# A change to a kernel

A Trainium2 kernel in raw Bass. Each change is traced through the code before it is run; then its result is given, and at the end why.

## The inputs

The reference program's inputs, by name, type and shape:

~~~text
x: float32 [64, 64, 128]
ctx_1024: float32 [64, 64, 128]
g_xattn: float32 [1]
g_ffn: float32 [1]
L0_ffn_shared_w1: float32 [512, 128]
L0_ffn_shared_w2: float32 [128, 512]
L0_ffn_experts_w1: float32 [8, 512, 128]
L0_ffn_experts_w2: float32 [8, 128, 512]
L0_ffn_gate_w: float32 [8, 128]
~~~

## The kernel

This version passes the check below. Parts that the changes do not touch are left out, as marked.

~~~python
import concourse.bass as bass
from concourse import mybir
from contextlib import ExitStack
def flamingo_gated_moe(nc, xP, ctxT, g_both, sw1T, sw2T, w1T, w2T, gateT, outP):
    f32 = mybir.dt.float32
    bf16 = mybir.dt.bfloat16
    i32 = mybir.dt.int32
    u32 = mybir.dt.uint32
    ALU = mybir.AluOpType
    ACT = mybir.ActivationFunctionType
    AX = mybir.AxisListType.X
    ds = bass.ds
    P = 128
    S = 64
    D = 128
    T = xP.shape[1]
    H = sw1T.shape[1]
    E = w1T.shape[1] // H
    STRIP = gateT.shape[1]
    K = 2
    TILES = T // P
    HC = H // P
    G = 4
    GROUPS = TILES // G
    GW = G * D
    EPS = 1e-5
    PARTS = 2
    GB = 4
    GC = 6
    STAGES = 3
    STAGE_TILES = (K * GB * G, (GROUPS - GB) * G, (GROUPS - GB) * G)
    FIRST_TILES = STAGE_TILES[0] + STAGE_TILES[1]
    KINDS = 4
    SEGMENTS = KINDS * E
    USED = (K * T + E * (P - 1)) // P
    def whole_pairs(tiles):
        return -(-(tiles * P - E * (2 * P - 1)) // (2 * P))
    PAIRS = whole_pairs(FIRST_TILES)
    FULL = 2 * PAIRS
    EARLY = 2 * whole_pairs(STAGE_TILES[0])
    FIRST_DONE = FIRST_TILES + E - 1
    GC_DONE = FIRST_DONE + (GC - GB) * G
    SPARE = USED - K * TILES
    P_SHIFT = P.bit_length() - 1
    PADS = E + SPARE
    REGION = T + P
    RANKED = 8
    ID, TOP, AT = D, D + 1, D + 1 + RANKED
    ROW = AT + RANKED
    X_RING = 12
    W_RING = 8
    Y_RING = 12
    H_SLOTS = 6
    SET = 4
    X_SETS = 3
    T_AHEAD = 6
    COMBINE_AT = FIRST_DONE + 3
    POWERS2 = 4
    LAST = GROUPS - 1
    AHEAD_OF_BLOCKS = 6
    sets = [range(max(0, a), min(USED, a + SET)) for a in range(FULL % SET - SET, USED, SET)]
    SETS = len(sets)
    set_of = {b: s for s, blocks in enumerate(sets) for b in blocks}
    set_from = {blocks[0]: s for s, blocks in enumerate(sets)}
    WEIGHTS = PAIRS + USED - FULL
    def weights_of(b):
        return b // 2 if b < FULL else b - PAIRS
    def first_of(i):
        return 2 * i if i < PAIRS else i + PAIRS
    def last_with(b):
        return b | 1 if b < FULL else b
    UP_BANKS, Y_BANKS = ((1, 2), (1, 2, 5, 6)), ((3, 7), (3, 7, 4))
    def bank_of(b, banks):
        return banks[0][b % len(banks[0])] if b < EARLY else banks[1][(b - EARLY) % len(banks[1])]
    def earlier(b, banks):
        return max((a for a in range(b) if bank_of(a, banks) == bank_of(b, banks)), default=-1)
    def up_ahead(b):
        return 2 if b < EARLY else 3
    LOADS = ((0, 1), (1, 2), (2, 4), (4, 6), (6, 8))
    load_of = [next(i for i, (a, b) in enumerate(LOADS) if a <= g < b) for g in range(GROUPS)]
    stack = ExitStack()
    with stack:
        def sb(name, shape, dt=f32):
            return stack.enter_context(nc.sbuf_tensor(name, shape, dt))
        def sem(name):
            return stack.enter_context(nc.semaphore(name))
        x_dram = nc.dram_tensor("expert_rows", ((E + 1) * REGION, ROW), f32, kind="Internal").ap()
        y_dram = nc.dram_tensor("y_rows", (K * T + PADS * P, D), f32, kind="Internal").ap()
        y_by_token = [y_dram[k * T:(k + 1) * T, :].rearrange("(p c) d -> p (c d)", p=P) for k in range(K)]
        xres = sb("xres", [P, T])
        kT = sb("kT", [D, T])
        nT = sb("nT", [D, T])
        n = sb("n", [P, TILES, ROW])
        pad = sb("pad", [P, PADS, ROW])
        sw1 = sb("sw1", [D, H])
        sw2 = sb("sw2", [P, HC * D])
        w2 = sb("w2", [P, E * HC * D])
        w1_ring = sb("w1_ring", [D, W_RING, H])
        gT = sb("gT", [D, STRIP])
        strips = sb("strips", [P, P])
        ident = sb("ident", [P, P])
        mask = sb("mask", [P, P])
        ident4 = sb("ident4", [P, G, P], bf16)
        before = sb("before", [P, P], bf16)
        not_before = sb("not_before", [P, P], bf16)
        ones = sb("ones", [P, P], bf16)
        expert_row = sb("expert_row", [P, E], u32)
        region_row = sb("region_row", [P, SEGMENTS - E])
        region_share = sb("region_share", [P, PARTS, E, G], bf16)
        block_start = sb("block_start", [P, USED])
        expert_step = sb("expert_step", [P, SEGMENTS])
        ones_s = sb("ones_s", [P, SEGMENTS])
        tanh_g = sb("tanh_g", [P, 2])
        stats = sb("stats", [P, 2, 2, G, 6])
        mv = sb("mv", [P, GROUPS + 3, 2, G, 2])
        var_eps = sb("var_eps", [P, GROUPS + 3, 2, G])
        rstd = sb("rstd", [P, GROUPS + 3, 2, G])
        shift = sb("shift", [P, GROUPS + 3, 2, G])
        neg_mean = sb("neg_mean", [P, GROUPS + 3, 2, G])
        half_bits = sb("half_bits", [P, 2, 2, G], i32)
        square = sb("square", [P, 2, 2, G])
        minus_half = sb("minus_half", [P, G])
        warm = sb("warm", [P, 512], bf16)
        spacer = sb("spacer", [P, 100])
        unused = sb("unused", [P, 2])
        q = sb("q", [P, 2, GW])
        scores = sb("scores", [P, 2, GW])
        sT = sb("sT", [P, 2, HC, GW])
        pick = sb("pick", [P, GROUPS, G, K, E])
        tally = sb("tally", [P, G + PARTS * E * (G + 1)], bf16)
        so_far = tally[:, 0:PARTS * E * (G + 1)].rearrange("p (e t) -> p e t", t=G + 1)
        to_add = tally[:, G:].rearrange("p (e t) -> p e t", t=G + 1)
        restart = sb("restart", [P, PARTS * E, G + 1], bf16)
        placed = sb("placed", [P, G, K, E])
        slot = sb("slot", [P, TILES, K], i32)
        second_at = sb("second_at", [P, (GROUPS - GB) * G])
        offset_at = sb("offset_at", [P, (GROUPS - GB) * G, E])
        offset = sb("offset", [P, (GROUPS - GB) * G])
        count = sb("count", [P, PARTS * E])
        count_gc = sb("count_gc", [P, E])
        count_early = sb("count_early", [P, E])
        capped = sb("capped", [P, 1 + E])
        taken = sb("taken", [P, E])
        base = sb("base", [P, 1])
        until = sb("until", [P, SEGMENTS - E])
        rows_i = sb("rows_i", [P, SEGMENTS], i32)
        rows = sb("rows", [P, SEGMENTS])
        length = sb("length", [P, SEGMENTS])
        starts = sb("starts", [P, SEGMENTS + 1])
# ... lines 150 to 166 left out
        dest = sb("dest", [P, USED], i32)
        x_ring = sb("x_ring", [P, X_RING, ROW])
        xT = sb("xT", [D, X_SETS, SET * P])
        hT = sb("hT", [P, H_SLOTS, H])
        y = sb("y", [P, Y_RING, D])
        bank = [stack.enter_context(nc.psum_tensor(f"bank{i}", [P, 512], f32)) for i in range(8)]
        ps_q, ps_n = bank[1], bank[2]
        ps_s = [bank[0], bank[4], bank[7], bank[5], bank[0], bank[7], bank[0], bank[7]]
        COPIED = (4, 5)
# ... lines 176 to 182 left out
        ps_x = bank[0]
# ... lines 184 to 196 left out
        scores_done = sem("scores_done")
        scores_copied = sem("scores_copied")
# ... lines 199 to 210 left out
        n_done = sem("n_done")
# ... lines 212 to 245 left out
        y_loaded = [[sem(f"y_loaded{k}_{g}") for g in range(GROUPS)] for k in range(K)]
        last_y_loaded = [sem(f"last_y_loaded{half}") for half in range(2)]
        last_added = sem("last_added")
        half_done = sem("half_done")
        out_done = sem("out_done")
        stored = sem("stored")
        def at_least(eng, semaphore, value):
            if value > 0:
                eng.wait_ge(semaphore, value)
        def last_of(s):
            return sets[s][-1] + 1
        def stage_of(g, k):
            return 0 if g < GB else 1 + k
        def ps_up(b):
            return bank[bank_of(b, UP_BANKS)]
        def ps_y(b):
            return bank[bank_of(b, Y_BANKS)][:, 0:D]
        def group(g):
            return slice(g * GW, (g + 1) * GW)
        def tile(g, t):
            return slice(g * GW + t * D, g * GW + (t + 1) * D)
        def half_cols(half):
            return slice(half * GW // 2, (half + 1) * GW // 2)
        def last_cols(half):
            return slice(LAST * GW + half * GW // 2, LAST * GW + (half + 1) * GW // 2)
        def in_range(g):
            return 0 <= g < GROUPS
        def masked(g):
            return scores[:, g] if g < 2 else hT[:, g - 2]
        def scored_in_bank_of(g):
            return max((a for a in range(g) if ps_s[a] is ps_s[g]), default=None)
        def first(g):
            return g, 1
        def second(g):
            return g + 2, 0
        block = stack.enter_context(nc.Block())
        @block.sync
        def _(sp):
            def load_tokens(i):
                a, b = LOADS[i]
                sp.dma_start(xres[:, a * GW:b * GW], xP[:, a * GW:b * GW]).then_inc(x_in[i], 16)
            def load_context(i):
                a, b = LOADS[i]
                sp.dma_start(kT[:, a * GW:b * GW], ctxT[:, a * GW:b * GW]).then_inc(ctx_in[i], 16)
            load_tokens(0)
            load_tokens(1)
            load_context(2)
# ... lines 293 to 299 left out
            load_tokens(4)
            for half in range(2):
                cols = slice(half * E * H // 2, (half + 1) * E * H // 2)
                sp.dma_start(w2[:, cols], w2T[:, cols]).then_inc(w2_in, 16)
            sp.wait_ge(consts_ready, 3)
            sp.dma_start(x_dram[E * REGION:E * REGION + SPARE * P, :].rearrange("(i p) d -> p i d", p=P), pad[:, E:, :]).then_inc(padded_out, 16)
# ... lines 306 to 308 left out
            def fill_end(e):
                sp.reg_load(end_reg[e % 2], end_row[0:1, e:e + 1])
                at = sp.snap(end_reg[e % 2], min_val=e * REGION, max_val=e * REGION + T)
                sp.dma_start(x_dram[ds(at, P), :], pad[:, e, :]).then_inc(padded_out, 16)
            def load_w1(i):
                slot_w = i % W_RING
                b = first_of(i)
                if b in (0, EARLY, FULL):
                    sp.wait_ge(tables_done, (0, EARLY, FULL).index(b) + 1)
                sp.reg_load(weight_reg[i % 2], weight_at[0:1, b:b + 1])
                at = sp.snap(weight_reg[i % 2], min_val=0, max_val=(E - 1) * H)
                at_least(sp, up_psum, last_with(first_of(i - W_RING)) + 1 if i >= W_RING else 0)
                sp.dma_start(w1_ring[:, slot_w], w1T[:, ds(at, H)]).then_inc(w1_in[slot_w], 16)
            def load_x(s):
                at_least(sp, xT_psum, s - X_SETS + 1)
                at_least(sp, gap_done, s - X_SETS + 1)
                for i, b in enumerate(sets[s]):
                    j = s % X_SETS * SET + i
                    sp.reg_load(row_reg[i % 2], row_at[0:1, b:b + 1])
                    at = sp.snap(row_reg[i % 2], min_val=0, max_val=E * REGION + (SPARE - 1) * P)
                    sp.dma_start(x_ring[:, j], x_dram[ds(at, P), :]).then_inc(x_loaded[j], 16)
            def y_complete(until):
                for j in range(Y_RING):
                    sp.wait_ge(scattered[j], 16 * len(range(j, until, Y_RING)))
            def load_y(k, g):
                sp.dma_start(second_rows[g] if k else kT[:, group(g)], y_by_token[k][:, group(g)]).then_inc(y_loaded[k][g], 16)
            def store(g):
                sp.wait_ge(out_done, g + 1)
                sp.dma_start(outP[:, group(g)], xres[:, group(g)]).then_inc(stored, 16)
# ... lines 338 to 375 left out
            for g in range(GC, LAST):
                load_y(1, g)
            for g in range(GC, LAST):
                store(g)
            sp.wait_ge(last_added, 2)
            sp.dma_start(outP[:, last_cols(1)], xres[:, last_cols(1)]).then_inc(stored, 16)
            sp.wait_ge(stored, 16 * (GROUPS + 1))
        @block.gpsimd
        def _(pool):
            step = [0]
            def chained(instruction):
                step[0] += 1
                instruction.then_inc(pool_steps, 1)
                pool.wait_ge(pool_steps, step[0])
            chained(pool.memset(minus_half[:, :], -0.5))
            chained(pool.memset(ident[:, :], 0.0))
            chained(pool.affine_select(out=ident[:, :], in_=ident[:, :], compare_op=ALU.not_equal, fill=1.0,
                                       base=0, pattern=[[-1, P]], channel_multiplier=1))
            chained(pool.memset(ident4[:, :, :], 0.0))
            chained(pool.affine_select(out=ident4[:, :, :], in_=ident4[:, :, :], compare_op=ALU.not_equal, fill=1.0,
                                       base=0, pattern=[[0, G], [-1, P]], channel_multiplier=1))
            chained(pool.memset(mask[:, :], 1.0))
            chained(pool.affine_select(out=mask[:, :], in_=mask[:, :], compare_op=ALU.is_ge, fill=0.0,
                                       base=0, pattern=[[1, P]], channel_multiplier=-1))
            chained(pool.affine_select(out=mask[:, S:P], in_=mask[:, S:P], compare_op=ALU.is_ge, fill=0.0,
                                       base=-S, pattern=[[0, P - S]], channel_multiplier=1))
            pool.memset(unused[:, 0:1], 0.0).then_inc(consts_ready, 1)
            def norm(slot_kind, done):
                slot, kind = slot_kind
                chained(pool.tensor_tensor(rstd[:, slot, kind], var_eps[:, slot, kind], minus_half[:, :], ALU.pow))
                pool.tensor_tensor(shift[:, slot, kind], neg_mean[:, slot, kind], rstd[:, slot, kind], ALU.mult).then_inc(done, 1)
            def norm1(g):
                pool.wait_ge(stats1_done, g + 1)
                norm(first(g), shift1_done)
            def norm2(g):
                pool.wait_ge(stats2_done, g + 1)
                norm(second(g), shift2_done)
            def routing_constants():
                chained(pool.memset(before[:, :], 1.0))
                chained(pool.affine_select(out=before[:, :], in_=before[:, :], compare_op=ALU.is_gt, fill=0.0,
                                           base=0, pattern=[[1, P]], channel_multiplier=-1))
                chained(pool.memset(ones[:, :], 1.0))
                chained(pool.affine_select(out=not_before[:, :], in_=ones[:, :], compare_op=ALU.is_ge, fill=0.0,
                                           base=0, pattern=[[-1, P]], channel_multiplier=1))
                chained(pool.iota(n[:, :, ID], pattern=[[1, TILES]], base=0, channel_multiplier=TILES,
                                  allow_small_or_imprecise_dtypes=True))
                chained(pool.iota(expert_row[:, :], pattern=[[1, E]], base=0, channel_multiplier=0,
                                  allow_small_or_imprecise_dtypes=True))
                chained(pool.iota(region_share[:, :, :, :], pattern=[[0, PARTS], [REGION // P, E], [0, G]], base=0,
                                  channel_multiplier=0, allow_small_or_imprecise_dtypes=True))
                for h in range(KINDS - 1):
                    chained(pool.iota(region_row[:, h * E:(h + 1) * E], pattern=[[REGION, E]], base=0,
                                      channel_multiplier=0, allow_small_or_imprecise_dtypes=True))
                pool.memset(unused[:, 1:2], 0.0).then_inc(consts_ready, 1)
            def block_constants():
                chained(pool.iota(block_start[:, :], pattern=[[P, USED]], base=0, channel_multiplier=0,
                                  allow_small_or_imprecise_dtypes=True))
                pool.wait_ge(cleared, 1)
                chained(pool.iota(pad[:, :, ID], pattern=[[P, PADS]], base=K * T, channel_multiplier=1,
                                  allow_small_or_imprecise_dtypes=True))
                pool.memset(unused[:, 0:1], 0.0).then_inc(consts_ready, 1)
            def scatter_x(g, t, k):
                i = g * G + t
                pool.indirect_dma_start(out=x_dram[:, :],
                                        out_offset=bass.IndirectOffsetOnAxis(ap=slot[:, i, k:k + 1], axis=0),
                                        in_=n[:, i, :], in_offset=None).then_inc(x_scattered[stage_of(g, k)], 16)
            def pause():
                chained(pool.memset(spacer[:, :], 0.0))
# ... lines 444 to 462 left out
            def scatter_y(b):
                j = b % Y_RING
                pool.wait_ge(y_done, b + 1)
                pool.indirect_dma_start(out=y_dram[:, :],
                                        out_offset=bass.IndirectOffsetOnAxis(ap=dest[:, b:b + 1], axis=0),
                                        in_=y[:, j], in_offset=None).then_inc(scattered[j], 16)
# ... lines 469 to 479 left out
        def _(act):
            act.dma_start(kT[:, 0:GW], ctxT[:, 0:GW]).then_inc(ctx_in[0], 16)
            act.dma_start(kT[:, GW:2 * GW], ctxT[:, GW:2 * GW]).then_inc(ctx_in[1], 16)
            act.dma_start(tanh_g[:, :], g_both).then_inc(g_in, 16)
            act.dma_start(gT[:, :], gateT).then_inc(gT_in, 16)
            act.preload_act_table(ACT.Silu)
            def centre_and_scale(g, half):
                slot, kind = first(g)
                if g < GROUPS // 2:
                    act.wait_ge(shift1_done, g + 1)
                else:
                    act.wait_ge(pairs_done, g // 2 - 1)
                at_least(act, attn_psum, g - 1)
                for t in range(half * G // 2, (half + 1) * G // 2):
                    act.activation(q[:, g % 2, t * D:(t + 1) * D], xres[:, tile(g, t)], ACT.Identity,
                                   bias=shift[:, slot, kind, t:t + 1], scale=rstd[:, slot, kind, t:t + 1]).then_inc(q_done, 1)
            def normalise(g, half):
                slot, kind = second(g)
                if g < POWERS2:
                    act.wait_ge(shift2_done, g + 1)
                else:
                    act.wait_ge(pairs_done, g // 2)
                for t in range(half * G // 2, (half + 1) * G // 2):
                    act.activation(n[:, g * G + t, 0:D], xres[:, tile(g, t)], ACT.Identity,
                                   bias=shift[:, slot, kind, t:t + 1], scale=rstd[:, slot, kind, t:t + 1]).then_inc(n_done, 1)
            def copy_scores(g):
                act.wait_ge(s_psum, g + 1)
                act.activation(masked(g), ps_s[g][:, :], ACT.Copy).then_inc(scores_copied, 1)
            def evacuate_nT(g):
                act.wait_ge(nT_psum, g + 1)
                act.activation(nT[:, group(g)], ps_n[:, :], ACT.Copy).then_inc(nT_done, 1)
            def evacuate_strips(g):
                act.wait_ge(strips_psum, g + 1)
                at_least(act, logit_psum, g)
                act.activation(strips[:, :], ps_strips, ACT.Copy).then_inc(strips_done, 1)
            def shared_silu(i):
                g = i // HC
                act.wait_ge(sup_psum, i + 1)
                at_least(act, sdown_done, g - 1)
                act.activation(sT[:, g % 2, i % HC], ps_sup[i % 2][:, :], ACT.Silu).then_inc(sT_done, 1)
            def copy_shared(g):
                act.wait_ge(sdown_done, g + 1)
                act.activation(shared[:, group(g)], ps_so[g][:, :], ACT.Copy, scale=tanh_g[:, 1:2]).then_inc(shared_out, 1)
            def tanh_gates():
                act.wait_ge(g_in, 16)
                act.activation(tanh_g[:, :], tanh_g[:, :], ACT.Tanh).then_inc(tanh_done, 1)
                act.wait_ge(tanh_done, 1)
                act.activation(half_g[:, :], tanh_g[:, 1:2], ACT.Copy, scale=0.5).then_inc(tanh_done, 1)
                act.wait_ge(tanh_done, 2)
            centre_and_scale(0, 0)
# ... lines 530 to 613 left out
            def set_gates(s):
                act.wait_ge(gap_done, s + 1)
                cols = slice(sets[s][0], last_of(s))
                act.activation(tanh_gap[:, cols], gap[:, cols], ACT.Tanh, scale=0.5).then_inc(gate_done, 1)
                act.wait_ge(gate_done, 2 * s + 1)
                act.activation(gate[:, cols], tanh_gap[:, cols], ACT.Identity, bias=half_g[:, :], scale=half_g[:, :])\
                    .then_inc(gate_done, 1)
            def silu(b):
                act.wait_ge(up_psum, b + 1)
                at_least(act, y_psum, last_with(b - H_SLOTS) + 1 if b >= H_SLOTS else 0)
                act.activation(hT[:, b % H_SLOTS], ps_up(b)[:, :], ACT.Silu).then_inc(hT_done, 1)
            def evacuate_y(b):
                act.wait_ge(y_psum, b + 1)
                at_least(act, scattered[b % Y_RING], 16 * (b // Y_RING))
                act.wait_ge(gate_done, 2 * (set_of[b] + 1))
                act.activation(y[:, b % Y_RING], ps_y(b), ACT.Copy, scale=gate[:, b:b + 1]).then_inc(y_done, 1)
            silu(0)
            copy_shared(LAST - 1)
# ... lines 632 to 648 left out
        def _(dve):
            step = [0]
            def chained(instruction):
                step[0] += 1
                instruction.then_inc(route, 1)
                dve.wait_ge(route, step[0])
            def mean_variance(g, slot_kind, which, part_done):
                slot, kind = slot_kind
                for t in range(G):
                    dve.bn_stats(stats[:, which, g % 2, t, :], xres[:, tile(g, t)]).then_inc(part_done, 1)
                dve.wait_ge(part_done, G * (2 * g + 1))
                for t in range(G):
                    dve.bn_aggr(mv[:, slot, kind, t, :], stats[:, which, g % 2, t, :]).then_inc(part_done, 1)
                dve.wait_ge(part_done, G * (2 * g + 2))
            def for_power(slot_kind):
                slot, kind = slot_kind
                dve.tensor_scalar(neg_mean[:, slot, kind], mv[:, slot, kind, :, 0], -1.0, None, ALU.mult)
                return dve.tensor_scalar(var_eps[:, slot, kind], mv[:, slot, kind, :, 1], EPS, None, ALU.add)
            def statistics1(g):
                dve.wait_ge(x_in[load_of[g]], 16)
                mean_variance(g, first(g), 0, stats1_part)
                if g < GROUPS // 2:
                    for_power(first(g)).then_inc(stats1_done, 1)
            def norms(slots, kinds):
                out, var = rstd[:, slots, kinds], var_eps[:, slots, kinds]
                bits, sq = half_bits[:, :, kinds], square[:, :, kinds]
                chained(dve.tensor_scalar(var, mv[:, slots, kinds, :, 1], EPS, None, ALU.add))
                chained(dve.tensor_scalar(bits, var.bitcast(i32), 1, None, ALU.logical_shift_right))
                chained(dve.tensor_scalar(out.bitcast(i32), bits, -1.0, float(0x5f3759df), ALU.mult, ALU.add))
                for _ in range(3):
                    chained(dve.tensor_tensor(sq, out, out, ALU.mult))
                    chained(dve.scalar_tensor_tensor(out=sq, in0=sq, scalar=-0.5, in1=var, op0=ALU.mult, op1=ALU.mult))
                    chained(dve.scalar_tensor_tensor(out=out, in0=sq, scalar=1.5, in1=out, op0=ALU.add, op1=ALU.mult))
                return dve.scalar_tensor_tensor(out=shift[:, slots, kinds], in0=mv[:, slots, kinds, :, 0], scalar=-1.0,
                                                in1=out, op0=ALU.mult, op1=ALU.mult)
            def mask_scores(g):
                if g == 0:
                    dve.wait_ge(consts_ready, 1)
                if g in COPIED:
                    dve.wait_ge(scores_copied, COPIED.index(g) + 1)
                else:
                    dve.wait_ge(s_psum, g + 1)
                from_ = masked(g) if g in COPIED else ps_s[g][:, :]
                dve.tensor_tensor(masked(g).rearrange("p (t d) -> p t d", d=P), from_.rearrange("p (t d) -> p t d", d=P),
                                  mask[:, :].unsqueeze(1).to_broadcast([P, G, P]), ALU.mult).then_inc(scores_done, 1)
            def residual(g):
                if g == 0:
                    dve.wait_ge(tanh_done, 1)
                dve.wait_ge(attn_psum, g + 1)
                dve.scalar_tensor_tensor(out=xres[:, group(g)], in0=ps_q[:, :], scalar=tanh_g[:, 0:1],
                                         in1=xres[:, group(g)], op0=ALU.mult, op1=ALU.add).then_inc(x1_done, 1)
            def statistics2(g):
                dve.wait_ge(x1_done, g + 1)
                mean_variance(g, second(g), 1, stats2_part)
                if g < POWERS2:
                    for_power(second(g)).then_inc(stats2_done, 1)
            def add_shared(g):
                dve.wait_ge(shared_out, g + 1)
                dve.tensor_tensor(xres[:, group(g)], xres[:, group(g)], shared[:, group(g)], ALU.add).then_inc(shared_done, 1)
            def choose(g):
                tiles = slice(g * G, (g + 1) * G)
                if g == 0:
                    dve.wait_ge(consts_ready, 2)
# ... lines 712 to 719 left out
                chained(dve.tensor_tensor(pick[:, g],
                                          n[:, tiles, AT:AT + K].bitcast(u32).unsqueeze(3).to_broadcast([P, G, K, E]),
                                          expert_row[:, :].unsqueeze(1).unsqueeze(1).to_broadcast([P, G, K, E]),
                                          ALU.is_equal))
                apart = E if g < GB else PARTS * E
                if g < GB:
                    chained(dve.tensor_tensor(to_add[:, 0:E, 1:].rearrange("p e t -> p t e"), pick[:, g, :, 0], pick[:, g, :, 1],
                                              ALU.add))
                else:
                    chained(dve.tensor_copy(to_add[:, :, 1:].rearrange("p e t -> p t e"),
                                            pick[:, g].rearrange("p t k e -> p t (k e)")))
                dve.tensor_tensor_scan(so_far[:, 0:apart].rearrange("p e t -> p (e t)"),
                                       restart[:, 0:apart].rearrange("p e t -> p (e t)"),
                                       to_add[:, 0:apart].rearrange("p e t -> p (e t)"), 0.0, ALU.mult, ALU.add)\
                    .then_inc(so_far_done, 1)
            def place(g):
# ... lines 736 to 746 left out
                else:
                    dve.tensor_tensor(placed[:, :, :, :].rearrange("p t k e -> p t (k e)"),
                                      pick[:, g].rearrange("p t k e -> p t (k e)"), at, ALU.mult).then_inc(pos_read, 1)
                dve.wait_ge(pos_read, g + 1)
                if g < GB:
# ... lines 752 to 755 left out
            def count_rows():
                dve.wait_ge(count_psum, 1)
                dve.tensor_copy(count[:, :], ps_pos[:, 0:PARTS * E]).then_inc(count_read, 1)
                dve.wait_ge(count_read, 1)
            def place_second():
                chained(dve.tensor_tensor(offset_at[:, :, :], pick[:, GB:, :, 1, :].rearrange("p g t e -> p (g t) e"),
                                          count[:, 0:E].unsqueeze(1).to_broadcast([P, (GROUPS - GB) * G, E]), ALU.mult))
                chained(dve.tensor_reduce(offset[:, :], offset_at[:, :, :], AX, ALU.add))
                dve.tensor_tensor(slot[:, GB * G:, 1], second_at[:, :], offset[:, :], ALU.add).then_inc(slots_done, 1)
            def whole_blocks(segments, shift):
                chained(dve.tensor_scalar(rows_i[:, segments], rows_i[:, segments], shift, shift, ALU.logical_shift_right,
                                          ALU.logical_shift_left))
                chained(dve.tensor_copy(rows[:, segments], rows_i[:, segments]))
# ... lines 769 to 787 left out
            def tables_early():
                dve.wait_ge(consts_ready, 3)
                chained(dve.tensor_copy(rows_i[:, 0:E], count_early[:, :]))
                whole_blocks(slice(0, E), P_SHIFT + 1)
                chained(dve.tensor_scalar(gain[:, 0:E], rows[:, 0:E], -1.0, float(REGION), ALU.mult, ALU.add))
                chained(dve.tensor_tensor_scan(upto[:, 0:E], ones_s[:, 0:E], rows[:, 0:E], 0.0, ALU.mult, ALU.add))
                look_up(0, EARLY, E, None)
            def early_rows():
                chained(dve.tensor_scalar(capped[:, 1:], upto[:, 0:E], float(EARLY * P), None, ALU.min))
                chained(dve.tensor_tensor(taken[:, :], capped[:, 1:], capped[:, 0:E], ALU.subtract))
                chained(dve.tensor_scalar(base[:, :], taken[:, 0:1], -float(EARLY * P), None, ALU.add))
                chained(dve.tensor_tensor(starts[:, 0:E], region_row[:, 0:E], taken[:, :], ALU.add))
            def tables_full():
                chained(dve.tensor_copy(rows_i[:, 0:E], count[:, 0:E]))
                whole_blocks(slice(0, E), P_SHIFT + 1)
                chained(dve.tensor_tensor(length[:, 0:E], rows[:, 0:E], taken[:, :], ALU.subtract))
                chained(dve.tensor_tensor(gain[:, 0:E - 1], starts[:, 1:E], starts[:, 0:E - 1], ALU.subtract))
                chained(dve.tensor_tensor(gain[:, 0:E - 1], gain[:, 0:E - 1], length[:, 0:E - 1], ALU.subtract))
                chained(dve.tensor_tensor_scan(upto[:, 0:E], ones_s[:, 0:E], length[:, 0:E], float(EARLY * P), ALU.mult, ALU.add))
                look_up(EARLY, FULL, E, base[0:1, :])
            def region_ends():
                first, total = slice(0, E), slice(2 * E, 3 * E)
                chained(dve.tensor_copy(until[:, first], count[:, 0:E]))
                chained(dve.tensor_tensor(until[:, E:2 * E], count[:, 0:E], count_gc[:, :], ALU.add))
                chained(dve.tensor_tensor(until[:, total], count[:, 0:E], count[:, E:], ALU.add))
                dve.tensor_tensor(end_row[:, :], until[0:1, total], region_row[0:1, 0:E], ALU.add).then_inc(end_row_done, 1)
            def tables_rest():
                chained(dve.tensor_scalar(rows_i[:, E:], until[:, :], float(P - 1), None, ALU.add))
                whole_blocks(slice(E, SEGMENTS), P_SHIFT)
                chained(dve.tensor_tensor(length[:, E:], rows[:, E:], rows[:, 0:SEGMENTS - E], ALU.subtract))
                chained(dve.tensor_tensor(starts[:, E:SEGMENTS], region_row[:, :], rows[:, 0:SEGMENTS - E], ALU.add))
                chained(dve.tensor_tensor(gain[:, :], starts[:, 1:], starts[:, 0:SEGMENTS], ALU.subtract))
                chained(dve.tensor_tensor(gain[:, :], gain[:, :], length[:, :], ALU.subtract))
                chained(dve.tensor_tensor_scan(upto[:, :], ones_s[:, :], length[:, :], float(EARLY * P), ALU.mult, ALU.add))
                look_up(FULL, USED, SEGMENTS, base[0:1, :])
# ... lines 823 to 853 left out
            mask_scores(5)
            norms(slice(4, 6), slice(1, 2)).then_inc(pairs_done, 1)
            mask_scores(6)
            residual(3)
# ... lines 858 to 866 left out
            statistics1(7)
            norms(slice(6, 8), slice(0, 2)).then_inc(pairs_done, 1)
            choose(2)
            place(2)
# ... lines 871 to 876 left out
            choose(4)
            norms(slice(8, 10), slice(0, 1)).then_inc(pairs_done, 1)
            place(4)
            tables_early()
# ... lines 881 to 886 left out
            def evacuate_xT(s):
                blocks = len(sets[s])
                dve.wait_ge(xT_psum, s + 1)
                at_least(dve, up_psum, last_of(s - X_SETS) if s >= X_SETS else 0)
                dve.tensor_copy(xT[:, s % X_SETS, 0:blocks * P], ps_x[:, 0:blocks * P]).then_inc(xT_done, 1)
                cols = slice(sets[s][0], last_of(s))
                ring = slice(s % X_SETS * SET, s % X_SETS * SET + blocks)
# ... lines 894 to 897 left out
                chained(dve.tensor_scalar(side[:, cols], is_second[:, cols], -2.0, 1.0, ALU.mult, ALU.add))
                dve.tensor_tensor(gap[:, cols], side[:, cols], margin[:, cols], ALU.mult).then_inc(gap_done, 1)
            def add_first(g):
                dve.wait_ge(y_loaded[0][g], 16)
                dve.tensor_tensor(xres[:, group(g)], xres[:, group(g)], kT[:, group(g)], ALU.add).then_inc(half_done, 1)
            def add_second(g):
                dve.wait_ge(half_done, g + 1)
                dve.wait_ge(y_loaded[1][g], 16)
                dve.tensor_tensor(xres[:, group(g)], xres[:, group(g)], second_rows[g], ALU.add).then_inc(out_done, 1)
            count_rows()
            place_second()
            for b in range(-T_AHEAD, USED):
# ... lines 910 to 919 left out
                if COMBINE_AT + 3 <= b < COMBINE_AT + 3 + GB:
                    add_first(b - COMBINE_AT - 3)
                    add_second(b - COMBINE_AT - 3)
            def add_last_half(half):
                cols = last_cols(half)
                dve.wait_ge(last_y_loaded[half], 16)
                dve.wait_ge(half_done, GROUPS + half)
                dve.tensor_tensor(xres[:, cols], xres[:, cols], second_rows[LAST][:, half_cols(half)], ALU.add)\
                    .then_inc(half_done, 1)
            def add_last_shared(half):
                cols = last_cols(half)
                dve.wait_ge(half_done, GROUPS + 1 + half)
                dve.wait_ge(sdown_done, GROUPS + half)
                dve.scalar_tensor_tensor(out=xres[:, cols], in0=ps_last_so[half][:, half_cols(half)], scalar=tanh_g[:, 1:2],
                                         in1=xres[:, cols], op0=ALU.mult, op1=ALU.add).then_inc(last_added, 1)
            for g in range(GB, GROUPS):
                add_first(g)
            for g in range(GB, LAST):
                add_second(g)
            add_last_half(0)
            add_last_half(1)
            add_last_shared(0)
            add_last_shared(1)
        @block.tensor
        def _(pe):
            def score(g):
                pe.wait_ge(ctx_in[load_of[g]], 16)
                if g == 0:
                    pe.wait_ge(consts_ready, 1)
                if scored_in_bank_of(g) in COPIED:
                    pe.wait_ge(scores_copied, COPIED.index(scored_in_bank_of(g)) + 1)
                elif scored_in_bank_of(g) is not None:
                    pe.wait_ge(scores_done, scored_in_bank_of(g) + 1)
                pe.matmul(ps_s[g][:, :], ident4[:, 0], ident4[:, :, :].rearrange("p t d -> p (t d)"), start=True, stop=False,
                          skip_group_check=True)
                for t in range(G):
                    k_t = kT[:, tile(g, t)]
                    last = pe.matmul(ps_s[g][:, t * P:(t + 1) * P], k_t, k_t, start=False, stop=(t == G - 1),
                                     skip_group_check=True)
                last.then_inc(s_psum, 1)
            def apply_scores(g):
                pe.wait_ge(scores_done, g + 1)
                at_least(pe, x1_done, g)
                for t in range(G):
                    pe.wait_ge(q_done, G * g + t + 1)
                    cols = slice(t * P, (t + 1) * P)
                    last = pe.matmul(ps_q[:, cols], masked(g)[:, cols], q[:, g % 2, cols], start=True, stop=True)
                last.then_inc(attn_psum, 1)
            def transpose_n(g):
                at_least(pe, strips_done, g)
                for t in range(G):
                    pe.wait_ge(n_done, G * g + t + 1)
                    last = pe.transpose(ps_n[:, t * P:(t + 1) * P], n[:, g * G + t, 0:D], ident[:, :])
                last.then_inc(nT_psum, 1)
            def logit_strips(g):
                if g == 0:
                    pe.wait_ge(gT_in, 16)
                pe.wait_ge(nT_done, g + 1)
                for t in range(G):
                    last = pe.matmul(ps_strips[t * STRIP:(t + 1) * STRIP, :], gT[:, :], nT[:, tile(g, t)], start=True, stop=True)
                last.then_inc(strips_psum, 1)
            def logits(g):
                pe.wait_ge(strips_done, g + 1)
                at_least(pe, pos_read, g)
                pe.transpose(ps_logit, strips[:, :], ident[:, :]).then_inc(logit_psum, 1)
            def positions(g):
                if g == 0:
                    pe.wait_ge(consts_ready, 2)
                pe.wait_ge(so_far_done, g + 1)
                apart = E if g < GB else PARTS * E
                out = ps_pos[:, 0:apart * G].rearrange("p (e t) -> p e t", t=G)
                pe.matmul(out, before[:, :], so_far[:, 0:apart, 1:], start=True, stop=False)
                pe.matmul(out, not_before[:, :], so_far[:, 0:apart, 0:G], start=False, stop=False)
                share = region_share[:, :, :, :].rearrange("p a e t -> p (a e) t")[:, 0:apart]
                last = pe.matmul(out, ones[:, :], share, start=False, stop=True)
                if g == GB - 1:
                    last = pe.matmul(ps_early, ones[:, :], so_far[:, 0:E, G], start=True, stop=True)
                if g == GC - 1:
                    last = pe.matmul(ps_gc, ones[:, :], so_far[:, E:, G], start=True, stop=True)
                last.then_inc(pos_psum, 1)
            def counts():
                pe.wait_ge(pos_read, GROUPS)
                pe.matmul(ps_pos[:, 0:PARTS * E], ones[:, :], so_far[:, :, G], start=True, stop=True)\
                    .then_inc(count_psum, 1)
            def shared_up(i):
                if i == 0:
                    pe.wait_ge(sw_in, 32)
                    pe.wait_ge(scores_done, 4)
                pe.wait_ge(nT_done, i // HC + 1)
                at_least(pe, sT_done, i - 1)
                c = i % HC
                pe.matmul(ps_sup[i % 2][:, :], sw1[:, c * P:(c + 1) * P], nT[:, group(i // HC)],
                          start=True, stop=True).then_inc(sup_psum, 1)
            def shared_down(g, t):
                cols = slice(t * P, (t + 1) * P)
                pe.wait_ge(sT_done, HC * (g + 1))
                if (g, t) == (0, 0):
                    pe.wait_ge(scores_done, 2)
                if (g, t) == (1, 0):
                    pe.wait_ge(scores_done, 8)
                at_least(pe, shared_out, g - 1)
                for c in range(HC):
                    last = pe.matmul(ps_so[g][:, cols], sT[:, g % 2, c, cols], sw2[:, c * D:(c + 1) * D],
                                     start=(c == 0), stop=(c == HC - 1))
                if t == G - 1:
                    last.then_inc(sdown_done, 1)
            def keep_warm(times):
                for _ in range(times):
                    pe.matmul(ps_warm[:, :], warm[:, 0:P], warm[:, :], start=True, stop=True)
# ... lines 1029 to 1121 left out
            shared_down(5, 1)
            positions(6)
            logit_strips(7)
            shared_down(5, 2)
            shared_up(26)
            logits(7)
            shared_up(27)
            shared_down(5, 3)
            positions(7)
            counts()
            def transpose_rows(s):
                if s == 0:
                    pe.wait_ge(scores_done, GROUPS)
                at_least(pe, xT_done, s)
                for i, b in enumerate(sets[s]):
                    j = s % X_SETS * SET + i
                    earlier = sum(1 for r in range(s % X_SETS, s, X_SETS) if len(sets[r]) > i)
                    pe.wait_ge(x_loaded[j], 16 * (earlier + 1))
                    last = pe.transpose(ps_x[:, i * P:(i + 1) * P], x_ring[:, j, 0:D], ident[:, :])
                last.then_inc(xT_psum, 1)
            weight_reg = [pe.alloc_register(f"pe_weight{i}") for i in range(4)]
            def set_weights(b):
                pe.reg_load(weight_reg[b % 4], weight_at[0:1, b:b + 1])
            def up(b):
                s = set_of[b]
                w = weights_of(b)
                pe.wait_ge(xT_done, s + 1)
                pe.wait_ge(w1_in[w % W_RING], 16 * (w // W_RING + 1))
                if earlier(b, UP_BANKS) >= 0:
                    pe.wait_ge(hT_done, earlier(b, UP_BANKS) + 1)
                elif bank_of(b, UP_BANKS) == 1:
                    pe.wait_ge(x1_done, GROUPS)
                elif bank_of(b, UP_BANKS) == 2:
                    pe.wait_ge(nT_done, GROUPS)
                else:
                    pe.wait_ge(sT_done, HC * LAST)
                i = first_of(w) - sets[s][0]
                width = 2 * P if b < FULL else P
                for j in range(H // width):
                    c = (b % 2) * (HC // 2) + j if b < FULL else j
                    last = pe.matmul(ps_up(b)[:, j * width:(j + 1) * width],
                                     w1_ring[:, w % W_RING, c * P:(c + 1) * P],
                                     xT[:, s % X_SETS, i * P:i * P + width], start=True, stop=True)
                last.then_inc(up_psum, 1)
            def hidden(b, c):
                if b < FULL:
                    at = (c % (HC // 2)) * 2 * P + (b % 2) * P
                    return hT[:, (b - b % 2 + c // (HC // 2)) % H_SLOTS, at:at + P]
                return hT[:, b % H_SLOTS, c * P:(c + 1) * P]
            def down(b):
                at = pe.snap(weight_reg[b % 4], min_val=0, max_val=(E - 1) * H)
                pe.wait_ge(hT_done, last_with(b) + 1)
                if earlier(b, Y_BANKS) >= 0:
# ... lines 1175 to 1177 left out
                elif bank_of(b, Y_BANKS) == 7:
                    pe.wait_ge(shared_out, LAST - 1)
                else:
                    pe.wait_ge(shared_out, LAST)
                for c in range(HC):
                    last = pe.matmul(ps_y(b), hidden(b, c), w2[:, ds(at + c * D, D)],
                                     start=(c == 0), stop=(c == HC - 1))
                last.then_inc(y_psum, 1)
            pe.wait_ge(w2_in, 32)
            pe.wait_ge(tables_done, 1)
# ... lines 1188 to 1214 left out
            for t in range(G):
# ... lines 1216 to 1222 left out
                if t % (G // 2) == G // 2 - 1:
                    last.then_inc(sdown_done, 1)
def kernel(**inputs):
    import numpy as np
    import concourse.bacc as bacc
    from concourse.bass_utils import run_bass_kernel_spmd
    P = 128
    x = np.asarray(inputs["x"])
    B, S, D = x.shape
    T = B * S
    w1, w2 = np.asarray(inputs["L0_ffn_experts_w1"]), np.asarray(inputs["L0_ffn_experts_w2"])
    sw1, sw2 = np.asarray(inputs["L0_ffn_shared_w1"]), np.asarray(inputs["L0_ffn_shared_w2"])
    E, H, _ = w1.shape
# ... lines 1236 to 1247 left out
    for name, a in laid_out.items():
        a = np.ascontiguousarray(a)
        arrays[f"in_{name}"] = a
        args.append(nc.dram_tensor(f"in_{name}", a.shape, mybir.dt.from_np(a.dtype), kind="ExternalInput").ap())
    out = nc.dram_tensor("out", (P, T), mybir.dt.float32, kind="ExternalOutput").ap()
# ... lines 1253 to 1256 left out
~~~

## The check

Each version is built for the chip and then run in the instruction-level simulator with its race detector on. The run must end, and the outputs must be finite and agree with the reference within bounds. A version can fail by a data race, a semaphore race, a deadlock, NaN or inf, wrong values, a read of memory that it has not written, or a refusal by the build. The simulator fills memory that was never written with NaN and refuses most reads of bytes that still belong to an earlier tile.

## Change 1, to the kernel above

~~~diff
--- before.py
+++ after.py
@@ -965,11 +965,16 @@
                     cols = slice(t * P, (t + 1) * P)
                     last = pe.matmul(ps_q[:, cols], masked(g)[:, cols], q[:, g % 2, cols], start=True, stop=True)
                 last.then_inc(attn_psum, 1)
+            def transpose(out, rows):
+                for r in range(0, P, P // 4):
+                    part = slice(r, r + P // 4)
+                    last = pe.transpose(out[:, part], rows[part], ident[part, part])
+                return last
             def transpose_n(g):
                 at_least(pe, strips_done, g)
                 for t in range(G):
                     pe.wait_ge(n_done, G * g + t + 1)
-                    last = pe.transpose(ps_n[:, t * P:(t + 1) * P], n[:, g * G + t, 0:D], ident[:, :])
+                    last = transpose(ps_n[:, t * P:(t + 1) * P], n[:, g * G + t, 0:D])
                 last.then_inc(nT_psum, 1)
             def logit_strips(g):
                 if g == 0:
@@ -1137,7 +1142,7 @@
                     j = s % X_SETS * SET + i
                     earlier = sum(1 for r in range(s % X_SETS, s, X_SETS) if len(sets[r]) > i)
                     pe.wait_ge(x_loaded[j], 16 * (earlier + 1))
-                    last = pe.transpose(ps_x[:, i * P:(i + 1) * P], x_ring[:, j, 0:D], ident[:, :])
+                    last = transpose(ps_x[:, i * P:(i + 1) * P], x_ring[:, j, 0:D])
                 last.then_inc(xT_psum, 1)
             weight_reg = [pe.alloc_register(f"pe_weight{i}") for i in range(4)]
             def set_weights(b):
~~~

### Trace

1. Hunks in diff order.
 - Hunk 1a adds a helper `transpose(out, rows)` on the tensor queue: four `pe.transpose` calls, with `part` = 0:32, 32:64, 64:96, 96:128.
 - Hunk 1b makes `transpose_n` call it, touching `ps_n` (bank 2), `n`, `ident` and `nT_psum`.
 - Hunk 2 makes `transpose_rows` call it, touching `ps_x` (bank 0), `x_ring`, `ident` and `xT_psum`. No wait or increment moves.

2. Names and shapes. The helper is defined inside the tensor block ahead of both users, and `pe.transpose` remains an attribute lookup, so `logits` is unaffected. For g=0, t=0, r=0, `rows[part]` is `n[0:32, 0, 0:128]`, shape [32,128]. `ident[0:32, 0:32]` is [32,32] and `out[:, 0:32]` is [128,32]. With out = in.T @ identity, K=32, M=128, N=32, which agrees. At r=96, `ident[96:128, 96:128]` is the diagonal block, so it is an identity too, and starts on the same partition as `rows[96:128]`. Starts 0/32/64/96 are the legal row tile positions. Everything is f32.

3. Values and coverage. Row p of the tile goes to column p: part r fills columns r to r+31 on all 128 output partitions. Over t=0..3 the columns are 0:512 of bank 2, the same bytes as before. Taken singly, each piece gives the right transpose.

4. Who writes the operands. `n[:, g*G+t, 0:D]` comes from ScalarE's `normalise`, with `.then_inc(n_done, 1)`. The queue waits `pe.wait_ge(n_done, G * g + t + 1)`: 1 for the first tile, 18 for g=4, t=1, and 32 for g=7, t=3. That wait precedes all four pieces. `x_ring[:, j]` is covered by `pe.wait_ge(x_loaded[j], 16 * (earlier + 1))`. Writing `ident` is Pool's work before its first `consts_ready` increment; `score(0)` waits for 1 on this queue, and the call order of `score` and `transpose_n` is partly left out, but the operand's whole range was already read at this point. These reads are sound.

5. Does the one increment cover four pieces? `last` is the r=96 piece of the final tile, and `last.then_inc(nT_psum, 1)` still increments once per group. The tensor engine's matmuls start and complete in program order, so the reader `evacuate_nT` (`act.wait_ge(nT_psum, g + 1)`) sees all 16 pieces. The same holds for `xT_psum` and `evacuate_xT`. Reuse of bank 2 stays guarded by `at_least(pe, strips_done, g)`, and of bank 0 by `at_least(pe, xT_done, s)`. Semaphore counts are unchanged.

6. Are neighbouring pieces safe against each other in PSUM? Before, one K=128 transpose occupied every row group. Now r=0 uses row group 0, r=32 row group 1, r=64 row group 2, r=96 row group 3. The Trainium skill, on TensorE (packing small matmuls), says matmuls in distinct row groups run concurrently, with starts about 4 ns apart. Each piece writes [128,32] into `ps_n[:, part]`, so all four quadrants of bank 2.
 In-order completion does not separate them: r=32 starts while r=0 is still streaming its 32 columns and draining. Columns 0:32 and 32:64 are disjoint bytes but the same bank and quadrants.

7. Is that overlap permitted? The Trainium skill, on PSUM collisions, says different row tiles cannot access one bank at the same time, that software must synchronise them, and that two such TensorE writes into one bank × quadrant raise the collision error at 4 or more fp32 columns per matmul. Each piece here has 32 columns. Between the pieces the loop body is only `last = pe.transpose(out[:, part], rows[part], ident[part, part])`: no increment, no wait. Nothing orders r=0 against r=32 except queue order, which is not enough across row tiles.

8. Boundaries. From t=0's r=96 to t=1's r=0 the row groups differ again, in the same bank; only an `n_done` wait, possibly already met, stands between. In `transpose_rows`, set s=0 does the same into bank 0, with up to four blocks of four pieces each; a middle set and the last repeat it. Each call has the conflict, so the first `transpose_n(0)` already shows it.

9. Accumulate bits. Fp32 transposes overwrite and nothing accumulates in these banks during the pieces, so clearing bits costs nothing. The omitted lines of `evacuate_xT` do not bear on this.

10. Weighing. Shapes, values, operand waits and counts close. One fault remains: unordered PSUM writes from different row tiles into one bank, present at every call and first in `transpose_n(0)` on bank 2. The forecast is a PSUM bank conflict reported as a race; the remaining doubt is whether the detector treats pieces on one queue as ordered.

Verdict before the run: it fails with a data race (chance of passing: 23 in 100).

### Result

The version failed with a data race.

~~~text
PsumBankConflict: PSUM bank conflict (core 0): PE WRITE(bank2) and the earlier PE WRITE(bank2) both use PSUM bank 2, partitions 0-31, and nothing orders them: the earlier instruction is PE instruction #47 and engine PE is only synchronized with PE instructions through #41. PSUM collision: two Tensor Engine matmuls from different row tiles (stationary operands at SBUF partitions 0 and 32, tiling mode 32x128) write the same PSUM bank quadrant (partitions 0-127 and 0-127) without ordering. The PE array runs different row tiles of one tiling mode concurrently; on trn2 this is NRT error 1004 (PSUM_COLLISION) at 4 or more fp32 columns per matmul and silently wrong sums at 1-2 columns.
Prior Instruction I-3640 :  PE Matmult wait:S[n_done]>=1 out=[dt.float32@bank2_set:[[512, 128], [1, 32]]] in=[dt.float32@ident_set:[[128, 32], [1, 32]], dt.float32@n_set:[[4640, 32], [1, 128]]] start_tensor_calc=True stop_tensor_calc=True is_transpose=True tile_size=(32, 128) tile_position=(0, 0) 
Current Instruction I-3641 :  PE Matmult out=[dt.float32@bank2_set+32:[[512, 128], [1, 32]]] in=[dt.float32@ident_set+4128:[[128, 32], [1, 32]], dt.float32@n_set+148480:[[4640, 32], [1, 128]]] start_tensor_calc=True stop_tensor_calc=True is_transpose=True tile_size=(32, 128) tile_position=(32, 0) 
~~~

## Trying a fix

Step 7 found it: instructions I-3640 and I-3641, at tile positions (0, 0) and (32, 0), both write bank 2. A repair must keep four pieces but share one row tile; slicing `out` by partitions gives each piece its own quadrant, in both callers.

~~~diff
--- before.py
+++ after.py
@@ -969,5 +969,5 @@
                 for r in range(0, P, P // 4):
                     part = slice(r, r + P // 4)
-                    last = pe.transpose(out[:, part], rows[part], ident[part, part])
+                    last = pe.transpose(out[part, :], rows[:, part], ident[:, :])
                 return last
             def transpose_n(g):
~~~

Each piece contracts all 128 rows, with `rows[:, part]` as [128,32], `ident` as [128,128] and `out[part, :]` as [32,128]. The row tile is always 0 and the pieces are column tiles in separate quadrants. Coverage and increments stay the same; `logit_strips` already gives one increment after several partition slices. The new risk is a refusal of a transpose in a 128x32 tile or of its start at partition 96, which seems small. Chance of passing: 90 in 100.

The patched version was refused by the build.

~~~text
DOES NOT COMPILE: (Matmult: I-3641)Source Kernel "kernel:"File "kernel.py",line 971 [INTERNAL_ERROR] [NCC_IBIR151] PSUM partition on transpose matrix multiplication outputs must be 0, got partition 32 instead!
[cut]
~~~

### A second try, on top of the first

The first fault was read rightly, but its patch fell short: the build refused it before any run, since the output of an fp32 transpose like these must start at PSUM partition 0 and I-3641 started at 32. Line 971 sliced `out` by partitions, so the pieces with `part` at 32, 64 and 96 all break that rule. Pieces of one such transpose must therefore start at output partition 0, as the change had them with its row slices, and the first message returns unless each row tile is ordered after its predecessor by a wait or an explicit drain. This repair restores those slices and supplies a completed semaphore increment between consecutive pieces, also from r=96 of one tile to r=0 of the next. After a call's final tile, `strips_done` or `xT_done` already orders the following call in that bank.

~~~diff
--- before.py
+++ after.py
@@ -250,4 +250,5 @@
         out_done = sem("out_done")
         stored = sem("stored")
+        pieces_done = sem("pieces_done")
         def at_least(eng, semaphore, value):
             if value > 0:
@@ -966,8 +967,13 @@
                     last = pe.matmul(ps_q[:, cols], masked(g)[:, cols], q[:, g % 2, cols], start=True, stop=True)
                 last.then_inc(attn_psum, 1)
-            def transpose(out, rows):
+            pieces = [0]
+            def transpose(out, rows, more):
                 for r in range(0, P, P // 4):
                     part = slice(r, r + P // 4)
-                    last = pe.transpose(out[part, :], rows[:, part], ident[:, :])
+                    last = pe.transpose(out[:, part], rows[part], ident[part, part])
+                    if more or part.stop < P:
+                        pieces[0] += 1
+                        last.then_inc(pieces_done, 1)
+                        pe.wait_ge(pieces_done, pieces[0])
                 return last
             def transpose_n(g):
@@ -975,5 +981,5 @@
                 for t in range(G):
                     pe.wait_ge(n_done, G * g + t + 1)
-                    last = transpose(ps_n[:, t * P:(t + 1) * P], n[:, g * G + t, 0:D])
+                    last = transpose(ps_n[:, t * P:(t + 1) * P], n[:, g * G + t, 0:D], t < G - 1)
                 last.then_inc(nT_psum, 1)
             def logit_strips(g):
@@ -1143,5 +1149,5 @@
                     earlier = sum(1 for r in range(s % X_SETS, s, X_SETS) if len(sets[r]) > i)
                     pe.wait_ge(x_loaded[j], 16 * (earlier + 1))
-                    last = transpose(ps_x[:, i * P:(i + 1) * P], x_ring[:, j, 0:D])
+                    last = transpose(ps_x[:, i * P:(i + 1) * P], x_ring[:, j, 0:D], i < len(sets[s]) - 1)
                 last.then_inc(xT_psum, 1)
             weight_reg = [pe.alloc_register(f"pe_weight{i}") for i in range(4)]
~~~

Every piece but the last of a call increments `pieces_done` on completion, and the queue waits for that count before the next row tile, so no two overlap in bank 2 or bank 0. The last piece carries only `nT_psum` or `xT_psum`. All outputs start at partition 0. A group adds 15 counts. Remaining risks are one more semaphore against the limit and a left-out caller; neither looks likely. Chance of passing: 87 in 100.

The patched version passed the check.

The run confirms the added waits: the conflict is gone and every output starts at partition 0. It was not run on a chip. The patch cures the fault in both callers but gives up all overlap between pieces, keeping only the four-way split. "must keep four pieces but share one row tile" in the first try is false: this version passes with four row tiles, each ordered by `pieces_done`.

## Why change 1 failed

The rule that decides the case is on the Trainium skill's PSUM page: TensorE writes from different row tiles may not meet in one bank × quadrant at the same time, and software has to order them. Queue order and disjoint columns do not. Before the change each `pe.transpose(..., ident[:, :])` had K=128 and took the whole array height, so no two row tiles existed in these banks and queue order was enough.

The first patch met a second rule, given by the build's refusal: the output of an fp32 transpose like these has to start at PSUM partition 0. Cutting such a transpose by output partitions into column tiles is therefore not open. Row pieces can stay only if a wait on the completion of one, or an explicit drain, precedes the next in the same bank.

A chip would be harmed: the same page reports error 1004 measured at 4 or more fp32 columns per matmul, and each piece has 32. This kernel on a chip: not run.

The trace in hindsight. Steps 6 and 7 decided it and hold: the four slices become four row groups, all writing every quadrant of one bank, with neither wait nor increment between them. Step 8 placed the first conflict in `transpose_n(0)`, as the run showed, and named the boundary from r=96 to the next tile's r=0, which the patched version also orders. The doubt in step 10 is settled: the detector does not take one queue as ordered across row tiles. The failing run stopped before `transpose_rows`, so its conflict on bank 0 rests on the code. The order of `score` and `transpose_n` calls in step 4 rests on left-out lines, and the verdict does not need it.

To carry over. When a full-height matmul or transpose is cut along the contraction partitions into pieces starting at 0, 32, 64 or 96, check that pieces from different row tiles of one tiling mode do not write the same PSUM bank and quadrant without a wait or an explicit drain between them; disjoint columns and program order on the tensor queue are not enough. An fp32 transpose like these cannot be moved to column tiles instead, because its output has to start at PSUM partition 0.
